# Four stacked cross-attention layers, the last three with RMS-normalised queries

A Trainium2 kernel in raw Bass, and a series of changes to it. Each change is traced through the code, then its result is given.

The batch of 128 is handled as 32 groups of four, and each group passes through layer 0 (16 heads of width 64) and layers 1 to 3 (16 heads of width 8). Tables of time slots, sorted by `g * PERIOD + slot`, fix the order in which each engine issues its steps, so several groups are in flight over rotating buffers such as `QT[s]`, `E[s][u]` and `inv[s]`. TensorE does the matmuls and transposes into eight PSUM banks, ScalarE copies results out and computes the exponentials, the Vector engine does maxima, subtractions, sums, reciprocals, residual adds and the "ms" inverse root, and GpSimd adds the bias and normalises. A `Signal` numbers the increments of one semaphore in issue order, and `Engine.wait_ge` waits for the count of a named event, leaving out a wait whose count that engine has already met.

## The inputs

The reference program's inputs, by name, type and shape:

~~~text
x: float32 [128, 64, 128]
ctx_2048: float32 [128, 64, 256]
mask_S_fk1: float32 [64]
mask_S_fk0: float32 [64]
L0_xattn_Wq: float32 [128, 1024]
L0_xattn_Wk: float32 [256, 1024]
L0_xattn_Wv: float32 [256, 1024]
L0_xattn_Wo: float32 [1024, 128]
L0_xattn_bo: float32 [128]
L0_xattn_token_indices_A: int32 [2]
L0_xattn_token_indices_B: int32 [2]
L1_xattn_wq: float32 [128, 128]
L1_xattn_wk: float32 [256, 32]
L1_xattn_wv: float32 [256, 32]
L1_xattn_wo: float32 [128, 128]
L1_xattn_norm_w: float32 [128]
L2_xattn_wq: float32 [128, 128]
L2_xattn_wk: float32 [256, 32]
L2_xattn_wv: float32 [256, 32]
L2_xattn_wo: float32 [128, 128]
L2_xattn_norm_w: float32 [128]
L3_xattn_wq: float32 [128, 128]
L3_xattn_wk: float32 [256, 32]
L3_xattn_wv: float32 [256, 32]
L3_xattn_wo: float32 [128, 128]
L3_xattn_norm_w: float32 [128]
~~~

## The kernel

This version passes the check below.

~~~python
from contextlib import ExitStack
import numpy as np
import concourse.bass as bass
from concourse import mybir
ALU = mybir.AluOpType
ACT = mybir.ActivationFunctionType
F32 = mybir.dt.float32
BF16 = mybir.dt.bfloat16
I32 = mybir.dt.int32
AX = mybir.AxisListType.X
B, S, C, CT = 128, 64, 128, 256
G = 4
T = G * S
NG = B // G
NP = G // 2
NS = 3
NC = 3
NK = 3
NV = 3
NVB = 5
NK3 = 3
EPS = 1e-5
SCALE8 = float(np.float32(1.0) / np.sqrt(8).astype(np.float32))
CUBE = 0.375
PERIOD = 49.059999999999704
PE_TIME = {
    "cT": {0: (0,)},
    "k": {0: (12.98, 18.65, 23.14, 43.68)},
    "v": {0: (32.53, 40.51, 45.03, 55.41)},
    "k3": {0: (62.78,)},
    "v3": {0: (88.3,)},
    "xT": {0: (60.47,)},
    "q0": {0: (74.93, 76.4, 79.76, 79.3)},
    "s": {0: (87.5, 84.62), 1: (123.91, 123.39), 2: (158.56, 158.34), 3: (197.05, 196.54)},
    "t": {0: (103.15, 101.88, 103.76, 102.13),
          1: (141.75, 146.62, 140.92, 147.12),
          2: (179.62, 181.95, 180.42, 181.76),
          3: (221.32, 215.61, 218.39, 211.66)},
    "pv0": {0: (106.06, 106.79)},
    "wo0": {0: (111.43,)},
    "xt": {1: (114.43,), 2: (152.99,), 3: (190.43,)},
    "q": {1: (120.7,), 2: (154.97,), 3: (192.8,)},
    "pv": {1: (149.89,), 2: (185.99,), 3: (222.09,)},
    "wo": {1: (152.03,), 2: (187.67,), 3: (225.66,)},
}
ACT_TIME = {
    "cT": {0: (1.81,)},
    "k": {0: (10.6, 20.07, 23.55, 45.85)},
    "v": {0: (36, 42.66, 46.13, 57.45)},
    "k3": {0: (64.77,)},
    "v3": {0: (88.42,)},
    "xT": {0: (63.96,)},
    "q0": {0: (79, 79.5, 80.81, 79.73)},
    "exp": {0: (89.49, 94.53, 99.22, 94.43),
            1: (132.07, 136.78, 127.8, 131.63),
            2: (161.67, 172.56, 161.29, 169.87),
            3: (210.29, 206.64, 203.49, 205.52)},
    "et": {0: (102.77, 102.15, 103.74, 102.61),
           1: (142.78, 147.69, 142.08, 148.09),
           2: (180.61, 185.8, 180.73, 185.51),
           3: (219.52, 216.48, 216.9, 216.12)},
    "pv0": {0: (107.75, 108.68)},
    "x2": {1: (115.55,), 2: (153.48,), 3: (189.61,)},
    "xt": {1: (117.44,), 2: (153.34,), 3: (190.81,)},
    "q": {1: (120.19,), 2: (156.01,), 3: (196.02,)},
    "pv": {1: (149.34,), 2: (185.91,), 3: (223.43,)},
}
DVE_TIME = {
    "max": {0: (88.68, 89.46, 85.23, 85.02),
            1: (126.87, 129.87, 122.56, 125.91),
            2: (161.48, 164.32, 159.39, 164.82),
            3: (199.66, 199.76, 196.55, 199.14)},
    "sub": {0: (89.29, 92.14, 89.2, 92.13),
            1: (128.61, 131.02, 124.6, 126.27),
            2: (162.23, 167.99, 161.55, 166.66),
            3: (202.27, 203.32, 202.25, 203.01)},
    "sum": {0: (93, 96.54, 99.15, 97.07),
            1: (131.6, 138.45, 129.7, 131.58),
            2: (167.1, 175.32, 166.89, 170.42),
            3: (213.54, 209.34, 204.94, 208.39)},
    "rcp": {0: (95.72, 97.87, 101.39, 98.07),
            1: (135.01, 138.9, 130.69, 141.67),
            2: (172.92, 176.12, 167.47, 175.3),
            3: (215.66, 211.41, 207.49, 208.57)},
    "wo0": {0: (116.85,)},
    "ssq": {1: (117.85,), 2: (155.71,), 3: (192.61,)},
    "ms": {1: (121.3,), 2: (157.35,), 3: (194.1,)},
    "wo": {1: (151.63,), 2: (189.03,), 3: (227.73,)},
}
POOL_TIME = {
    "xb": {0: (65.79,)},
    "nrm": {0: (97.82, 98.76, 102.99, 99.91),
            1: (136.49, 142.23, 132.46, 143.07),
            2: (173.83, 175.61, 169.51, 174.51),
            3: (215.59, 209.69, 202.58, 209.52)},
}
SP_TIME = {
    "cT": {0: (98.8,)},
    "kr": {1: (77.48,), 2: (83.46,), 3: (96.16,)},
    "xT": {0: (132.03,)},
    "st": {0: (233.76,)},
}
ON_ACT = ("xT", "q0", "pv0", "xt", "q", "pv", "cT", "k", "v", "v3", "k3")
ON_DVE = ("wo0", "wo")
def steps(table):
    timed = [(g * PERIOD + slot, kind, g, l, u) for g in range(NG) for kind, layers in table.items()
             for l, slots in layers.items() for u, slot in enumerate(slots)]
    return [st for _, *st in sorted(timed)]
PE_ORDER, ACT_ORDER, DVE_ORDER, POOL_ORDER = (
    [tuple(st) for st in steps(table)] for table in (PE_TIME, ACT_TIME, DVE_TIME, POOL_TIME))
SP_ORDER = [tuple(st) for st in steps(SP_TIME)]
class Signal:
    def __init__(self, ctx, nc, name, events, inc=1):
        self.name, self.sem = name, ctx.enter_context(nc.semaphore(name))
        self.value = {ev: inc * (i + 1) for i, ev in enumerate(events)}
class Engine:
    def __init__(self, e):
        self.e, self.met = e, {}
    def wait_ge(self, signal, *events):
        v = max(signal.value[ev] for ev in events)
        if self.met.get(signal.name, 0) < v:
            self.met[signal.name] = v
            self.e.wait_ge(signal.sem, v)
def xattn_kernel(nc, t):
    with ExitStack() as ctx:
        def sb(name, shape, dt=F32):
            return ctx.enter_context(nc.sbuf_tensor(name, shape, dt))
        def of(order, *kinds):
            return [st for st in order if st[0] in kinds]
        def signal(name, events, inc=1):
            return Signal(ctx, nc, name, events, inc)
        banks = [ctx.enter_context(nc.psum_tensor(f"bank{i}", [128, 512], F32)) for i in range(8)]
        ident = sb("ident", [128, 128])
        wq0 = sb("wq0", [128, 1024])
        wk0 = sb("wk0", [128, 2, 1024])
        wv0 = sb("wv0", [128, 2, 1024])
        wo0 = sb("wo0", [128, 8, 128])
        bo = sb("bo", [128, C])
        nw = sb("nw", [128, 3])
        wqs = sb("wqs", [128, 3, 128])
        wks = sb("wks", [128, 2, 3, 32])
        wvs = sb("wvs", [128, 2, 3, 32])
        wos = sb("wos", [128, 3, 128])
        BV = sb("BV", [128, 128], BF16)
        BI = sb("BI", [128, 512], BF16)
        xin = [sb(f"xin{s}", [128, NP, C]) for s in range(NS)]
        xN = [sb(f"xN{s}", [128, NP, C]) for s in range(NS)]
        xT = [sb(f"xT{s}", [128, T]) for s in range(NS)]
        inv = [sb(f"inv{s}", [128, NP]) for s in range(NS)]
        nt = [sb(f"nt{s}", [128, 4, NP]) for s in range(NS)]
        QT = [sb(f"QT{s}", [128, 8, T]) for s in range(NS)]
        E = [[sb(f"E{s}_{u}", [128, 512]) for u in range(4)] for s in range(NS)]
        stat = [[sb(f"st{s}_{u}", [128, 24]) for u in range(4)] for s in range(NS)]
        cin = [sb(f"cin{i}", [128, NP, CT]) for i in range(3)]
        cT = [sb(f"cT{i}", [128, 2, T]) for i in range(NC)]
        VB = [sb(f"VB{i}", [128, G, 6 * 48]) for i in range(NVB)]
        K3 = [sb(f"K3{i}", [96, T]) for i in range(NK3)]
        KB = [[sb(f"KB{l}_{i}", [128, 4 * T]) for i in range(2)] for l in range(3)]
        KT = [sb(f"KT{i}", [128, 8, T]) for i in range(NK)]
        V = [sb(f"V{i}", [128, NP, 1024]) for i in range(NV)]
        x_r = t["x"].rearrange("(n p b) s c -> n (b s) p c", p=NP, b=2)
        c_r = t["ctx_2048"].rearrange("(n p b) s c -> n (b s) p c", p=NP, b=2)
        o_r = t["out"].rearrange("(n p b) s c -> n (b s) p c", p=NP, b=2)
        def heads(ap):
            return ap.rearrange("p (h k) -> p h k", k=64)
        def wide(ap):
            return ap.rearrange("p (h a) -> p h a", a=1).to_broadcast([128, 8, 64])
        bank_of, before = {}, {}
        for n, st in enumerate(of(PE_ORDER, "s")):
            bank_of[st] = banks[2 * (n % 2):2 * (n % 2) + 2]
            before[st] = of(PE_ORDER, "s")[n - 2:n - 1] if n >= 2 else []
        held, n = [None] * 4, 0
        for st in of(PE_ORDER, *ON_ACT, *ON_DVE, "t"):
            at = [(n + i) % 4 for i in range(2 if st[0] == "pv0" else 1)]
            n += len(at)
            before[st] = [held[i] for i in at if held[i]]
            bank_of[st] = [banks[4 + i] for i in at] if st[0] == "pv0" else banks[4 + at[0]]
            for i in at:
                held[i] = st
        l_ident = signal("l_ident", ["ident"], 16)
        l_wq, l_wk, l_wv = (signal(n, [n], 16) for n in ("l_wq", "l_wk", "l_wv"))
        l_sm = signal("l_sm", range(17), 16)
        l_b = signal("l_b", range(5), 16)
        l_bias = signal("l_bias", range(24), 16)
        l_x = [signal(f"l_x{s}", range(s, NG, NS), 16) for s in range(NS)]
        l_c = [signal(f"l_c{i}", range(i, NG, 3), 16) for i in range(3)]
        s_o = [signal(f"s_o{s}", range(s, NG, NS), 16) for s in range(NS)]
        l_kb = [[signal(f"l_kb{l}_{i}", [(g, n) for g in range(i, NG, 2) for n in range(16)], 16) for i in range(2)]
                for l in range(3)]
        g_zero = signal("g_zero", ["BV", "BI", "KB", *range(NVB)])
        g_xb = signal("g_xb", of(POOL_ORDER, "xb"))
        g_nrm = signal("g_nrm", of(POOL_ORDER, "nrm"))
        d_setup = signal("d_setup", range(40))
        d_w = signal("d_w", range(3))
        p_ev = signal("p_ev", of(PE_ORDER, *ON_ACT, *ON_DVE))
        p_s = signal("p_s", of(PE_ORDER, "s"))
        p_t = signal("p_t", of(PE_ORDER, "t"))
        a_ev = signal("a_ev", of(ACT_ORDER, *ON_ACT))
        a_x2 = signal("a_x2", of(ACT_ORDER, "x2"))
        a_exp = signal("a_exp", of(ACT_ORDER, "exp"))
        a_et = signal("a_et", of(ACT_ORDER, "et"))
        d_ev = signal("d_ev", of(DVE_ORDER, *ON_DVE))
        d_inv = signal("d_inv", [(*st[1:], i) for st in of(DVE_ORDER, "ms") for i in range(10)])
        d_ssq = signal("d_ssq", of(DVE_ORDER, "ssq"))
        d_max = signal("d_max", of(DVE_ORDER, "max"))
        d_sub = signal("d_sub", of(DVE_ORDER, "sub"))
        d_sum = signal("d_sum", of(DVE_ORDER, "sum"))
        d_rcp = signal("d_rcp", of(DVE_ORDER, "rcp"))
        scratch = QT[-1][0:1, :, :].rearrange("p j n -> p (j n)")
        at = [0]
        def tmp(words, pattern=None, dt=F32, **dims):
            ap = scratch[:, at[0]:at[0] + words]
            at[0] += words
            ap = ap if dt == F32 else ap.bitcast(dt)
            return ap.rearrange(pattern, **dims) if pattern else ap
        idx, idf, neg, iota = tmp(4, dt=I32), tmp(4), tmp(4), tmp(64)
        mk = tmp(128, "p (k n) -> p k n", k=2)
        eq = tmp(256, "p (k n) -> p k n", k=4)
        inn = tmp(192, "p (k n) -> p k n", k=3)
        vv = tmp(128, "p (k n) -> p k n", k=2)
        vb = tmp(192, "p (i k n) -> p i k n", dt=BF16, i=3, k=2)
        vrow = tmp(384, "p (i k b n) -> p i k b n", dt=BF16, i=3, k=2, b=2)
        irow = tmp(512, "p (k j n) -> p k j n", dt=BF16, k=2, j=8)
        def sync_program(e):
            w = Engine(e)
            e.dma_start(ident[:, :], t["c_ident"]).then_inc(l_ident.sem, 16)
            e.dma_start(xin[0][:, :, :], x_r[0]).then_inc(l_x[0].sem, 16)
            e.dma_start(cin[0][:, :, :], c_r[0]).then_inc(l_c[0].sem, 16)
            e.dma_start(wq0[:, :], t["L0_xattn_Wq"]).then_inc(l_wq.sem, 16)
            e.dma_start(wk0[:, :, :], t["L0_xattn_Wk"].rearrange("(k p) n -> p k n", p=128)).then_inc(l_wk.sem, 16)
            e.dma_start(wv0[:, :, :], t["L0_xattn_Wv"].rearrange("(k p) n -> p k n", p=128)).then_inc(l_wv.sem, 16)
            for l in range(3):
                n = f"L{l + 1}_xattn_"
                e.dma_start(wqs[:, l, :], t[n + "wq"]).then_inc(l_sm.sem, 16)
                e.dma_start(wks[:, :, l, :], t[n + "wk"].rearrange("(k p) n -> p k n", p=128)).then_inc(l_sm.sem, 16)
                e.dma_start(wvs[:, :, l, :], t[n + "wv"].rearrange("(k p) n -> p k n", p=128)).then_inc(l_sm.sem, 16)
                e.dma_start(wos[:, l, :], t[n + "wo"]).then_inc(l_sm.sem, 16)
                e.dma_start(nw[:, l:l + 1], t[n + "norm_w"].rearrange("(c a) -> c a", a=1)).then_inc(l_sm.sem, 16)
            row = t["L0_xattn_bo"]
            e.dma_start(bo[:, :], bass.AP(row.tensor, row.offset, [[0, 128], [1, C]])).then_inc(l_sm.sem, 16)
            e.dma_start(wo0[:, :, :], t["L0_xattn_Wo"].rearrange("(j p) n -> p j n", p=128)).then_inc(l_sm.sem, 16)
            for s in range(1, NS):
                e.dma_start(xin[s][:, :, :], x_r[s]).then_inc(l_x[s].sem, 16)
            for i in range(1, 3):
                e.dma_start(cin[i][:, :, :], c_r[i]).then_inc(l_c[i].sem, 16)
            e.dma_start(idx[:, 0:2], t["L0_xattn_token_indices_A"].rearrange("(a n) -> a n", a=1)).then_inc(l_b.sem, 16)
            e.dma_start(idx[:, 2:4], t["L0_xattn_token_indices_B"].rearrange("(a n) -> a n", a=1)).then_inc(l_b.sem, 16)
            e.dma_start(iota[:, :], t["c_iota"]).then_inc(l_b.sem, 16)
            e.dma_start(mk[:, 0, :], t["mask_S_fk1"].rearrange("(a n) -> a n", a=1)).then_inc(l_b.sem, 16)
            e.dma_start(mk[:, 1, :], t["mask_S_fk0"].rearrange("(a n) -> a n", a=1)).then_inc(l_b.sem, 16)
            w.wait_ge(d_setup, setup_steps - 1)
            w.wait_ge(g_zero, "BI")
            for half in range(2):
                for k in range(2):
                    for i in range(3):
                        r = 64 * half + 3 * k + i
                        e.dma_start(BV[r:r + 1, :], vrow[:, i, k, :, :].rearrange("a b n -> a (b n)")
                                    ).then_inc(l_bias.sem, 16)
                        e.dma_start(BI[r:r + 1, :], irow[:, k, :, :].rearrange("a b n -> a (b n)")
                                    ).then_inc(l_bias.sem, 16)
            for kind, g, l, u in SP_ORDER:
                s = g % NS
                if kind == "xT" and g + NS < NG:
                    w.wait_ge(d_ev, ("wo0", g, 0, 0))
                    e.dma_start(xin[s][:, :, :], x_r[g + NS]).then_inc(l_x[s].sem, 16)
                elif kind == "cT" and g + 3 < NG:
                    w.wait_ge(p_ev, ("cT", g, 0, 0))
                    e.dma_start(cin[g % 3][:, :, :], c_r[g + 3]).then_inc(l_c[g % 3].sem, 16)
                elif kind == "kr":
                    w.wait_ge(a_ev, ("k3", g, 0, 0))
                    w.wait_ge(g_zero, "KB")
                    if g >= 2:
                        w.wait_ge(p_s, ("s", g - 2, l, 0), ("s", g - 2, l, 1))
                    for r in range(4):
                        for i in range(4):
                            to, src = 32 * r + 8 * i, 32 * (l - 1) + 8 * i
                            e.dma_start(KB[l - 1][g % 2][to:to + 8, T * i:T * i + T], K3[g % NK3][src:src + 8, :]
                                        ).then_inc(l_kb[l - 1][g % 2].sem, 16)
                elif kind == "st":
                    w.wait_ge(d_ev, ("wo", g, 3, 0))
                    e.dma_start(o_r[g], xN[s][:, :, :]).then_inc(s_o[s].sem, 16)
            for g in range(NG - NS, NG):
                w.wait_ge(s_o[g % NS], g)
        def gpsimd_program(e):
            w = Engine(e)
            e.memset(BV[:, :], 0.0).then_inc(g_zero.sem, 1)
            e.memset(BI[:, :], 0.0).then_inc(g_zero.sem, 1)
            for l in range(3):
                for i in range(2):
                    m = e.memset(KB[l][i][:, :], 0.0)
            m.then_inc(g_zero.sem, 1)
            for i in range(NVB):
                e.memset(VB[i][:, :, :], 0.0).then_inc(g_zero.sem, 1)
            w.wait_ge(l_sm, 16)
            for kind, g, l, u in POOL_ORDER:
                s = g % NS
                if kind == "xb":
                    w.wait_ge(p_ev, ("xT", g, 0, 0))
                    e.tensor_tensor(xin[s][:, :, :], xin[s][:, :, :],
                                    bo[:, :].rearrange("p (a c) -> p a c", a=1).to_broadcast([128, NP, C]), ALU.add
                                    ).then_inc(g_xb.sem, 1)
                elif kind == "nrm":
                    E3 = heads(E[s][u][:, :])
                    w.wait_ge(d_rcp, ("rcp", g, l, u))
                    e.tensor_tensor(E3, E3, wide(stat[s][u][:, 16:24]), ALU.mult).then_inc(g_nrm.sem, 1)
        def tensor_program(e):
            w = Engine(e)
            def to_rows(bank, lo, src, st):
                m = e.transpose(bank[:, lo:lo + 128], src, ident[:, :])
                if st:
                    m.then_inc(p_ev.sem, 1)
            w.wait_ge(l_ident, "ident")
            for st in PE_ORDER:
                kind, g, l, u = st
                s, bank = g % NS, bank_of[st]
                for old in before[st]:
                    if kind == "s":
                        w.wait_ge(d_sub, ("sub", *old[1:3], 2 * old[3]), ("sub", *old[1:3], 2 * old[3] + 1))
                    elif old[0] == "t":
                        w.wait_ge(a_et, ("et", *old[1:]))
                    elif old[0] in ON_ACT:
                        w.wait_ge(a_ev, old)
                    else:
                        w.wait_ge(d_ev, old)
                cTg, KTg, Vg, VBg = cT[g % NC], KT[g % NK], V[g % NV], VB[g % NVB]
                if kind == "cT":
                    w.wait_ge(l_c[g % 3], g)
                    for k in range(2):
                        for p in range(NP):
                            to_rows(bank, T * k + 128 * p, cin[g % 3][:, p, 128 * k:128 * k + 128],
                                    k == 1 and p == NP - 1)
                elif kind == "k":
                    w.wait_ge(a_ev, ("cT", g, 0, 0))
                    w.wait_ge(l_wk, "l_wk")
                    for jj in range(2):
                        j = 2 * u + jj
                        for k in range(2):
                            m = e.matmul(bank[:, T * jj:T * jj + T], wk0[:, k, 128 * j:128 * j + 128], cTg[:, k, :],
                                         start=(k == 0), stop=(k == 1))
                    m.then_inc(p_ev.sem, 1)
                elif kind == "v":
                    w.wait_ge(a_ev, ("cT", g, 0, 0))
                    w.wait_ge(l_wv, "l_wv")
                    p, half = u // 2, u % 2
                    for k in range(2):
                        m = e.matmul(bank[:, :], cTg[:, k, 128 * p:128 * p + 128],
                                     wv0[:, k, 512 * half:512 * half + 512], start=(k == 0), stop=(k == 1))
                    m.then_inc(p_ev.sem, 1)
                elif kind == "v3":
                    w.wait_ge(a_ev, ("cT", g, 0, 0))
                    w.wait_ge(l_sm, 16)
                    for p in range(NP):
                        for k in range(2):
                            m = e.matmul(bank[:, 96 * p:96 * p + 96], cTg[:, k, 128 * p:128 * p + 128],
                                         wvs[:, k, :, :].rearrange("p l n -> p (l n)"), start=(k == 0), stop=(k == 1))
                    m.then_inc(p_ev.sem, 1)
                elif kind == "k3":
                    w.wait_ge(a_ev, ("cT", g, 0, 0))
                    w.wait_ge(l_sm, 16)
                    for k in range(2):
                        m = e.matmul(bank[0:96, 0:T], wks[:, k, :, :].rearrange("p l n -> p (l n)"), cTg[:, k, :],
                                     start=(k == 0), stop=(k == 1))
                    m.then_inc(p_ev.sem, 1)
                elif kind == "xT":
                    w.wait_ge(l_x[s], g)
                    for p in range(NP):
                        to_rows(bank, 128 * p, xin[s][:, p, :], p == NP - 1)
                elif kind == "q0":
                    w.wait_ge(a_ev, ("xT", g, 0, 0))
                    w.wait_ge(l_wq, "l_wq")
                    for jj in range(2):
                        j = 2 * u + jj
                        m = e.matmul(bank[:, T * jj:T * jj + T], wq0[:, 128 * j:128 * j + 128], xT[s][:, :],
                                     start=True, stop=True)
                    m.then_inc(p_ev.sem, 1)
                elif kind == "s" and l == 0:
                    w.wait_ge(l_bias, 23)
                    for b2 in range(2):
                        for h2 in range(2):
                            lo = 64 * h2
                            e.matmul(bank[h2][64 * b2:64 * b2 + 64, :], BV[lo:lo + 64, 64 * b2:64 * b2 + 64],
                                     BI[lo:lo + 64, :], start=True, stop=False, skip_group_check=True)
                    w.wait_ge(a_ev, *[("q0", g, 0, i) for i in range(4)])
                    w.wait_ge(a_ev, *[("k", g, 0, i) for i in range(4)])
                    for jj in range(4):
                        for b2 in range(2):
                            for par in range(2):
                                for h2 in range(2):
                                    lo, n, j, c = 64 * h2, 128 * u + 64 * b2, 2 * jj + par, 128 * jj + 64 * b2
                                    m = e.matmul(bank[h2][64 * par:64 * par + 64, c:c + 64],
                                                 QT[s][lo:lo + 64, j, n:n + 64], KTg[lo:lo + 64, j, n:n + 64],
                                                 start=False, stop=True, skip_group_check=True)
                    m.then_inc(p_s.sem, 1)
                elif kind == "s":
                    w.wait_ge(a_ev, ("q", g, l, 0))
                    w.wait_ge(l_kb[l - 1][g % 2], (g, 15))
                    for p in range(NP):
                        for b2 in range(2):
                            for i in range(2):
                                lo, b = 32 * (2 * u + i), 2 * p + b2
                                m = e.matmul(bank[i][64 * b2:64 * b2 + 64, 256 * p:256 * p + 256],
                                             QT[s][lo:lo + 32, 0, 64 * b:64 * b + 64],
                                             KB[l - 1][g % 2][lo:lo + 32, :].rearrange(
                                                 "p (g n) -> p g n", g=4)[:, :, 64 * b:64 * b + 64],
                                             start=True, stop=True)
                    m.then_inc(p_s.sem, 1)
                elif kind == "t":
                    w.wait_ge(g_nrm, ("nrm", g, l, u))
                    for k in range(4):
                        m = e.transpose(bank[:, 128 * k:128 * k + 128], E[s][u][:, 128 * k:128 * k + 128], ident[:, :])
                    m.then_inc(p_t.sem, 1)
                elif kind == "pv0":
                    w.wait_ge(a_et, ("et", g, 0, 2 * u), ("et", g, 0, 2 * u + 1))
                    w.wait_ge(a_ev, ("v", g, 0, 2 * u), ("v", g, 0, 2 * u + 1))
                    for j in range(8):
                        for h2 in range(2):
                            for b2 in range(2):
                                lo, h = 64 * b2, 2 * j + h2
                                m = e.matmul(bank[b2][64 * h2:64 * h2 + 64, 64 * j:64 * j + 64],
                                             Vg[lo:lo + 64, u, 64 * h:64 * h + 64],
                                             E[s][2 * u + h2][lo:lo + 64, 64 * j:64 * j + 64], start=True, stop=True)
                    m.then_inc(p_ev.sem, 1)
                elif kind == "wo0":
                    w.wait_ge(l_sm, 16)
                    w.wait_ge(a_ev, ("pv0", g, 0, 0), ("pv0", g, 0, 1))
                    for p in range(NP):
                        for j in range(8):
                            m = e.matmul(bank[:, 128 * p:128 * p + 128], QT[s][:, j, 128 * p:128 * p + 128],
                                         wo0[:, j, :], start=(j == 0), stop=(j == 7))
                    m.then_inc(p_ev.sem, 1)
                elif kind == "q":
                    w.wait_ge(a_ev, ("xt", g, l, 0))
                    w.wait_ge(d_w, 2)
                    m = e.matmul(bank[:, 0:T], wqs[:, l - 1, :], xT[s][:, :], start=True, stop=True)
                    m.then_inc(p_ev.sem, 1)
                elif kind == "xt":
                    w.wait_ge(d_ev, ("wo0" if l == 1 else "wo", g, l - 1, 0))
                    for p in range(NP):
                        to_rows(bank, 128 * p, xN[s][:, p, :], p == NP - 1)
                elif kind == "pv":
                    w.wait_ge(a_et, *[("et", g, l, i) for i in range(4)])
                    w.wait_ge(a_ev, ("v3", g, 0, 0))
                    for b in range(G):
                        for gp in range(2):
                            for r in range(4):
                                n, c = 256 * (b // 2) + 128 * gp + 64 * (b % 2), 96 * (l - 1) + 32 * gp
                                m = e.matmul(bank[32 * r:32 * r + 32, 64 * b:64 * b + 64], VBg[:, b, c:c + 32],
                                             E[s][r][:, n:n + 64], start=(gp == 0), stop=(gp == 1))
                    m.then_inc(p_ev.sem, 1)
                elif kind == "wo":
                    w.wait_ge(a_ev, ("pv", g, l, 0))
                    for p in range(NP):
                        m = e.matmul(bank[:, 128 * p:128 * p + 128], QT[s][:, 1, 128 * p:128 * p + 128],
                                     wos[:, l - 1, :], start=True, stop=True)
                    m.then_inc(p_ev.sem, 1)
        def scalar_program(e):
            w = Engine(e)
            for st in ACT_ORDER:
                kind, g, l, u = st
                s, bank = g % NS, bank_of.get(st)
                if kind == "cT":
                    w.wait_ge(p_ev, st)
                    if g >= NC:
                        w.wait_ge(p_ev, ("v3", g - NC, 0, 0), ("k3", g - NC, 0, 0), *[(k, g - NC, 0, i) for k in "kv" for i in range(4)])
                    e.copy(cT[g % NC][:, :, :].rearrange("p k n -> p (k n)"), bank[:, :]).then_inc(a_ev.sem, 1)
                elif kind == "k":
                    w.wait_ge(p_ev, st)
                    if g >= NK:
                        w.wait_ge(p_s, ("s", g - NK, 0, 0), ("s", g - NK, 0, 1))
                    e.copy(KT[g % NK][:, 2 * u:2 * u + 2, :].rearrange("p j n -> p (j n)"), bank[:, :]
                           ).then_inc(a_ev.sem, 1)
                elif kind == "v":
                    w.wait_ge(p_ev, st)
                    if g >= NV:
                        w.wait_ge(p_ev, ("pv0", g - NV, 0, 0), ("pv0", g - NV, 0, 1))
                    e.copy(V[g % NV][:, u // 2, 512 * (u % 2):512 * (u % 2) + 512], bank[:, :]).then_inc(a_ev.sem, 1)
                elif kind == "v3":
                    w.wait_ge(p_ev, st)
                    w.wait_ge(g_zero, NVB - 1)
                    if g >= NVB:
                        w.wait_ge(p_ev, ("pv", g - NVB, 3, 0))
                    for g2 in range(2):
                        for b2 in range(2):
                            m = e.copy(
                                VB[g % NVB][64 * g2:64 * g2 + 64, :, :].rearrange(
                                    "q (p b) (i c) -> q p b i c", b=2, c=48)[:, :, b2, :, 8 * g2:8 * g2 + 8],
                                bank[64 * b2:64 * b2 + 64, 0:96 * NP].rearrange(
                                    "q (p i g d) -> q p i g d", p=NP, i=6, g=2)[:, :, :, g2, :])
                    m.then_inc(a_ev.sem, 1)
                elif kind == "k3":
                    w.wait_ge(p_ev, st)
                    if g >= NK3:
                        for i in range(3):
                            w.wait_ge(l_kb[i][(g - NK3) % 2], (g - NK3, 15))
                    e.copy(K3[g % NK3][:, :], bank[0:96, 0:T]).then_inc(a_ev.sem, 1)
                elif kind == "xT":
                    w.wait_ge(p_ev, st)
                    if g >= NS:
                        w.wait_ge(p_ev, ("q", g - NS, 3, 0))
                    e.copy(xT[s][:, :], bank[:, 0:T]).then_inc(a_ev.sem, 1)
                elif kind == "q0":
                    w.wait_ge(p_ev, st)
                    w.wait_ge(l_bias, 23)
                    if g >= NS:
                        w.wait_ge(p_ev, ("wo", g - NS, 3, 0))
                        w.wait_ge(d_ssq, ("ssq", g - NS, 3, 0))
                    e.mul(QT[s][:, 2 * u:2 * u + 2, :].rearrange("p j n -> p (j n)"), bank[:, :], 0.125
                          ).then_inc(a_ev.sem, 1)
                elif kind == "exp":
                    w.wait_ge(d_sub, ("sub", g, l, u))
                    if l == 0:
                        e.activation(E[s][u][:, :], E[s][u][:, :], ACT.Exp, scale=1.0).then_inc(a_exp.sem, 1)
                    else:
                        w.wait_ge(d_inv, (g, l, 0, 9))
                        for p in range(NP):
                            m = e.activation(E[s][u][:, 256 * p:256 * p + 256], E[s][u][:, 256 * p:256 * p + 256],
                                             ACT.Exp, scale=inv[s][:, p:p + 1])
                        m.then_inc(a_exp.sem, 1)
                elif kind == "et":
                    w.wait_ge(p_t, ("t", g, l, u))
                    e.copy(E[s][u][:, :], bank_of["t", g, l, u][:, :]).then_inc(a_et.sem, 1)
                elif kind == "pv0":
                    w.wait_ge(p_ev, st)
                    for b2 in range(2):
                        n = 128 * u + 64 * b2
                        m = e.copy(QT[s][:, :, n:n + 64], bank[b2][:, :].rearrange("p (j n) -> p j n", j=8))
                    m.then_inc(a_ev.sem, 1)
                elif kind == "x2":
                    w.wait_ge(d_ev, ("wo0" if l == 1 else "wo", g, l - 1, 0))
                    if l == 1:
                        w.wait_ge(p_ev, ("wo0", g, 0, 0))
                    else:
                        w.wait_ge(d_ssq, ("ssq", g, l - 1, 0))
                    e.activation(QT[s][:, 2, :], xN[s][:, :, :].rearrange("p k c -> p (k c)"), ACT.Square
                                 ).then_inc(a_x2.sem, 1)
                elif kind == "xt":
                    w.wait_ge(p_ev, st)
                    w.wait_ge(p_ev, *([("q0", g, 0, i) for i in range(4)] if l == 1 else [("q", g, l - 1, 0)]))
                    e.copy(xT[s][:, :], bank[:, 0:T]).then_inc(a_ev.sem, 1)
                elif kind == "q":
                    w.wait_ge(p_ev, st)
                    e.copy(QT[s][:, 0, :], bank[:, 0:T]).then_inc(a_ev.sem, 1)
                elif kind == "pv":
                    w.wait_ge(p_ev, st)
                    e.copy(QT[s][:, 1, :], bank[:, 0:T]).then_inc(a_ev.sem, 1)
        def vector_setup(e, w):
            n = [0]
            def then(m):
                m.then_inc(d_setup.sem, 1)
                e.wait_ge(d_setup.sem, n[0] + 1)
                n[0] += 1
            w.wait_ge(l_b, 4)
            then(e.tensor_copy(idf[:, :], idx[:, :]))
            then(e.tensor_scalar(neg[:, :], idf[:, :], 0.0, 64.0, ALU.is_lt, ALU.mult))
            then(e.tensor_tensor(idf[:, :], idf[:, :], neg[:, :], ALU.add))
            for i in range(4):
                then(e.tensor_scalar(eq[:, i, :], iota[:, :], idf[:, i:i + 1], None, ALU.is_equal))
            then(e.tensor_tensor(inn[:, 0, :], eq[:, 0, :], eq[:, 1, :], ALU.max))
            then(e.tensor_tensor(inn[:, 1, :], eq[:, 2, :], eq[:, 3, :], ALU.max))
            then(e.tensor_tensor(inn[:, 2, :], inn[:, 0, :], inn[:, 1, :], ALU.mult))
            then(e.tensor_tensor(inn[:, 0, :], inn[:, 0, :], inn[:, 2, :], ALU.subtract))
            for i in range(8):
                then(e.tensor_copy(irow[:, :, i, :], inn[:, 0:2, :]))
            then(e.tensor_scalar(mk[:, :, :], mk[:, :, :], -1.0, 1.0, ALU.mult, ALU.add))
            then(e.tensor_scalar(vv[:, :, :], mk[:, :, :], -20.0, None, ALU.mult))
            for i in range(3):
                then(e.tensor_copy(vb[:, i, :, :], vv[:, :, :]))
                if i < 2:
                    then(e.tensor_tensor(vv[:, :, :], vv[:, :, :], vb[:, i, :, :], ALU.subtract))
            for b in range(2):
                then(e.tensor_copy(vrow[:, :, :, b, :], vb[:, :, :, :]))
            w.wait_ge(l_sm, 16)
            for l in range(3):
                e.tensor_scalar(wqs[:, l, :], wqs[:, l, :], nw[:, l:l + 1], CUBE * CUBE * SCALE8, ALU.mult, ALU.mult
                                ).then_inc(d_w.sem, 1)
            return n[0]
        setup_steps = 28
        def vector_program(e):
            w = Engine(e)
            assert vector_setup(e, w) == setup_steps
            w.wait_ge(l_ident, "ident")
            for st in DVE_ORDER:
                kind, g, l, u = st
                s, bank = g % NS, bank_of.get(st)
                if kind == "max":
                    w.wait_ge(p_s, ("s", g, l, u // 2))
                    if g >= NS and l == 0:
                        w.wait_ge(g_nrm, ("nrm", g - NS, 3, u))
                    e.tensor_reduce(stat[s][u][:, 0:8], heads(bank_of["s", g, l, u // 2][u % 2][:, :]), AX, ALU.max
                                    ).then_inc(d_max.sem, 1)
                elif kind == "sub":
                    w.wait_ge(d_max, ("max", g, l, u))
                    if g >= NS and l == 0:
                        w.wait_ge(p_ev, ("pv", g - NS, 3, 0))
                    e.tensor_tensor(heads(E[s][u][:, :]), heads(bank_of["s", g, l, u // 2][u % 2][:, :]), wide(stat[s][u][:, 0:8]),
                                    ALU.subtract).then_inc(d_sub.sem, 1)
                elif kind == "sum":
                    w.wait_ge(a_exp, ("exp", g, l, u))
                    e.tensor_reduce(stat[s][u][:, 8:16], heads(E[s][u][:, :]), AX, ALU.add).then_inc(d_sum.sem, 1)
                elif kind == "rcp":
                    w.wait_ge(d_sum, ("sum", g, l, u))
                    e.reciprocal(stat[s][u][:, 16:24], stat[s][u][:, 8:16]).then_inc(d_rcp.sem, 1)
                elif kind == "wo0":
                    w.wait_ge(p_ev, st)
                    w.wait_ge(g_xb, ("xb", g, 0, 0))
                    if g >= NS:
                        w.wait_ge(s_o[s], g - NS)
                    e.tensor_tensor(xN[s][:, :, :].rearrange("p k c -> p (k c)"), bank[:, 0:T],
                                    xin[s][:, :, :].rearrange("p k c -> p (k c)"), ALU.add).then_inc(d_ev.sem, 1)
                elif kind == "wo":
                    w.wait_ge(p_ev, st)
                    x_all = xN[s][:, :, :].rearrange("p k c -> p (k c)")
                    e.tensor_tensor(x_all, bank[:, 0:T], x_all, ALU.add).then_inc(d_ev.sem, 1)
                elif kind == "ssq":
                    w.wait_ge(a_x2, ("x2", g, l, 0))
                    if l == 1 and g >= NS:
                        w.wait_ge(d_inv, (g - NS, 3, 0, 9))
                    e.tensor_reduce(nt[s][:, 0, :], QT[s][:, 2, :].rearrange("p (k c) -> p k c", k=NP), AX, ALU.add
                                    ).then_inc(d_ssq.sem, 1)
                elif kind == "ms":
                    v, y, h, x = (nt[s][:, k, :] for k in range(4))
                    w.wait_ge(d_ssq, ("ssq", g, l, 0))
                    e.tensor_scalar(v, v, 1.0 / C, EPS, ALU.mult, ALU.add).then_inc(d_inv.sem, 1)
                    w.wait_ge(d_inv, (g, l, 0, 0))
                    e.tensor_scalar(y.bitcast(I32), v.bitcast(I32), -0.5, float(0x5F3759DF), ALU.mult, ALU.add
                                    ).then_inc(d_inv.sem, 1)
                    for i, scale, out in ((1, 1.0, y), (5, CUBE * CUBE, inv[s][:, :])):
                        w.wait_ge(d_inv, (g, l, 0, i))
                        e.tensor_tensor(x, y, y, ALU.mult).then_inc(d_inv.sem, 1)
                        w.wait_ge(d_inv, (g, l, 0, i + 1))
                        e.scalar_tensor_tensor(out=h, in0=x, scalar=scale, in1=v, op0=ALU.mult, op1=ALU.mult
                                               ).then_inc(d_inv.sem, 1)
                        w.wait_ge(d_inv, (g, l, 0, i + 2))
                        e.scalar_tensor_tensor(out=x, in0=h, scalar=-10.0 / 3.0, in1=h, op0=ALU.add, op1=ALU.mult
                                               ).then_inc(d_inv.sem, 1)
                        w.wait_ge(d_inv, (g, l, 0, i + 3))
                        e.scalar_tensor_tensor(out=out, in0=x, scalar=5.0, in1=y, op0=ALU.add, op1=ALU.mult
                                               ).then_inc(d_inv.sem, 1)
        block = ctx.enter_context(nc.Block())
        @block.sync
        def _(e):
            sync_program(e)
        @block.tensor
        def _(e):
            tensor_program(e)
        @block.scalar
        def _(e):
            scalar_program(e)
        @block.vector
        def _(e):
            vector_program(e)
        @block.gpsimd
        def _(e):
            gpsimd_program(e)
_INS = ["x", "ctx_2048", "mask_S_fk1", "mask_S_fk0", "L0_xattn_Wq", "L0_xattn_Wk", "L0_xattn_Wv", "L0_xattn_Wo",
        "L0_xattn_bo", "L0_xattn_token_indices_A", "L0_xattn_token_indices_B"] + [
    f"L{l}_xattn_{n}" for l in (1, 2, 3) for n in ("wq", "wk", "wv", "wo", "norm_w")]
def kernel(**inputs):
    import concourse.bacc as _bacc
    from concourse.bass_utils import run_bass_kernel_spmd as _run
    nc = _bacc.Bacc("TRN2", target_bir_lowering=False, num_devices=1)
    arrays, args = {}, {}
    def give(name, a):
        arrays[f"in_{name}"] = a
        args[name] = nc.dram_tensor(f"in_{name}", a.shape, mybir.dt.from_np(a.dtype), kind="ExternalInput").ap()
    for name in _INS:
        a = np.asarray(inputs[name])
        if name.endswith("_wq"):
            a = a.reshape(C, 4, 4, 8).transpose(0, 2, 1, 3).reshape(C, C)
        elif name.endswith("_wo"):
            a = a.reshape(4, 4, 8, C).transpose(1, 0, 2, 3).reshape(C, C)
        give(name, np.ascontiguousarray(a))
    rows = np.arange(128)
    give("c_ident", np.eye(128, dtype=np.float32))
    give("c_iota", np.arange(64, dtype=np.float32)[None, :])
    args["out"] = nc.dram_tensor("out_0", (B, S, C), F32, kind="ExternalOutput").ap()
    xattn_kernel(nc, args)
    r = _run(nc, [arrays], core_ids=[0])
    return r.results[0]["out_0"]
~~~

## The check

Each version is built for the chip and then run in the instruction-level simulator with its race detector on. The run must end, and the outputs must be finite and agree with the reference within bounds. A version can fail by a data race (a PSUM bank conflict among them), a semaphore race, a deadlock, NaN or inf, wrong values, a read of memory that it has not written, or a refusal by the build. The simulator fills memory that was never written with NaN and refuses most reads of bytes that still belong to an earlier tile.

## Change 1, to the kernel above

~~~diff
--- before.py
+++ after.py
@@ -89,6 +89,7 @@
 }
 POOL_TIME = {
     "xb": {0: (65.79,)},
+    "ms": {1: (121.3,), 2: (157.35,), 3: (194.1,)},
     "nrm": {0: (97.82, 98.76, 102.99, 99.91),
             1: (136.49, 142.23, 132.46, 143.07),
             2: (173.83, 175.61, 169.51, 174.51),
@@ -143,6 +144,7 @@
         wos = sb("wos", [128, 3, 128])
         BV = sb("BV", [128, 128], BF16)
         BI = sb("BI", [128, 512], BF16)
+        powers = sb("powers", [128, 2, NP])
         xin = [sb(f"xin{s}", [128, NP, C]) for s in range(NS)]
         xN = [sb(f"xN{s}", [128, NP, C]) for s in range(NS)]
         xT = [sb(f"xT{s}", [128, T]) for s in range(NS)]
@@ -189,6 +191,8 @@
                 for l in range(3)]
         g_zero = signal("g_zero", ["BV", "BI", "KB", *range(NVB)])
         g_xb = signal("g_xb", of(POOL_ORDER, "xb"))
+        g_ms = signal("g_ms", of(POOL_ORDER, "ms"))
+        g_inv = signal("g_inv", of(POOL_ORDER, "ms"))
         g_nrm = signal("g_nrm", of(POOL_ORDER, "nrm"))
         d_setup = signal("d_setup", range(40))
         d_w = signal("d_w", range(3))
@@ -200,7 +204,6 @@
         a_exp = signal("a_exp", of(ACT_ORDER, "exp"))
         a_et = signal("a_et", of(ACT_ORDER, "et"))
         d_ev = signal("d_ev", of(DVE_ORDER, *ON_DVE))
-        d_inv = signal("d_inv", [(*st[1:], i) for st in of(DVE_ORDER, "ms") for i in range(10)])
         d_ssq = signal("d_ssq", of(DVE_ORDER, "ssq"))
         d_max = signal("d_max", of(DVE_ORDER, "max"))
         d_sub = signal("d_sub", of(DVE_ORDER, "sub"))
@@ -285,6 +288,8 @@
             w = Engine(e)
             e.memset(BV[:, :], 0.0).then_inc(g_zero.sem, 1)
             e.memset(BI[:, :], 0.0).then_inc(g_zero.sem, 1)
+            e.memset(powers[:, 0, :], C * EPS)
+            e.memset(powers[:, 1, :], -0.5)
             for l in range(3):
                 for i in range(2):
                     m = e.memset(KB[l][i][:, :], 0.0)
@@ -292,7 +297,8 @@
             for i in range(NVB):
                 e.memset(VB[i][:, :, :], 0.0).then_inc(g_zero.sem, 1)
             w.wait_ge(l_sm, 16)
-            for kind, g, l, u in POOL_ORDER:
+            for st in POOL_ORDER:
+                kind, g, l, u = st
                 s = g % NS
                 if kind == "xb":
                     w.wait_ge(p_ev, ("xT", g, 0, 0))
@@ -303,6 +309,13 @@
                     E3 = heads(E[s][u][:, :])
                     w.wait_ge(d_rcp, ("rcp", g, l, u))
                     e.tensor_tensor(E3, E3, wide(stat[s][u][:, 16:24]), ALU.mult).then_inc(g_nrm.sem, 1)
+                elif kind == "ms":
+                    w.wait_ge(d_ssq, ("ssq", g, l, 0))
+                    if l == 1 and g >= NS:
+                        w.wait_ge(a_exp, *[("exp", g - NS, 3, i) for i in range(4)])
+                    e.tensor_tensor(nt[s][:, 1, :], nt[s][:, 0, :], powers[:, 0, :], ALU.add).then_inc(g_ms.sem, 1)
+                    w.wait_ge(g_ms, st)
+                    e.tensor_tensor(inv[s][:, :], nt[s][:, 1, :], powers[:, 1, :], ALU.pow).then_inc(g_inv.sem, 1)
         def tensor_program(e):
             w = Engine(e)
             def to_rows(bank, lo, src, st):
@@ -511,7 +524,7 @@
                     if l == 0:
                         e.activation(E[s][u][:, :], E[s][u][:, :], ACT.Exp, scale=1.0).then_inc(a_exp.sem, 1)
                     else:
-                        w.wait_ge(d_inv, (g, l, 0, 9))
+                        w.wait_ge(g_inv, ('ms', g, l, 0))
                         for p in range(NP):
                             m = e.activation(E[s][u][:, 256 * p:256 * p + 256], E[s][u][:, 256 * p:256 * p + 256],
                                              ACT.Exp, scale=inv[s][:, p:p + 1])
@@ -571,7 +584,7 @@
                 then(e.tensor_copy(vrow[:, :, :, b, :], vb[:, :, :, :]))
             w.wait_ge(l_sm, 16)
             for l in range(3):
-                e.tensor_scalar(wqs[:, l, :], wqs[:, l, :], nw[:, l:l + 1], CUBE * CUBE * SCALE8, ALU.mult, ALU.mult
+                e.tensor_scalar(wqs[:, l, :], wqs[:, l, :], nw[:, l:l + 1], SCALE8 * C ** .5, ALU.mult, ALU.mult
                                 ).then_inc(d_w.sem, 1)
             return n[0]
         setup_steps = 28
@@ -614,28 +627,9 @@
                 elif kind == "ssq":
                     w.wait_ge(a_x2, ("x2", g, l, 0))
                     if l == 1 and g >= NS:
-                        w.wait_ge(d_inv, (g - NS, 3, 0, 9))
+                        w.wait_ge(g_inv, ('ms', g - NS, 3, 0))
                     e.tensor_reduce(nt[s][:, 0, :], QT[s][:, 2, :].rearrange("p (k c) -> p k c", k=NP), AX, ALU.add
                                     ).then_inc(d_ssq.sem, 1)
-                elif kind == "ms":
-                    v, y, h, x = (nt[s][:, k, :] for k in range(4))
-                    w.wait_ge(d_ssq, ("ssq", g, l, 0))
-                    e.tensor_scalar(v, v, 1.0 / C, EPS, ALU.mult, ALU.add).then_inc(d_inv.sem, 1)
-                    w.wait_ge(d_inv, (g, l, 0, 0))
-                    e.tensor_scalar(y.bitcast(I32), v.bitcast(I32), -0.5, float(0x5F3759DF), ALU.mult, ALU.add
-                                    ).then_inc(d_inv.sem, 1)
-                    for i, scale, out in ((1, 1.0, y), (5, CUBE * CUBE, inv[s][:, :])):
-                        w.wait_ge(d_inv, (g, l, 0, i))
-                        e.tensor_tensor(x, y, y, ALU.mult).then_inc(d_inv.sem, 1)
-                        w.wait_ge(d_inv, (g, l, 0, i + 1))
-                        e.scalar_tensor_tensor(out=h, in0=x, scalar=scale, in1=v, op0=ALU.mult, op1=ALU.mult
-                                               ).then_inc(d_inv.sem, 1)
-                        w.wait_ge(d_inv, (g, l, 0, i + 2))
-                        e.scalar_tensor_tensor(out=x, in0=h, scalar=-10.0 / 3.0, in1=h, op0=ALU.add, op1=ALU.mult
-                                               ).then_inc(d_inv.sem, 1)
-                        w.wait_ge(d_inv, (g, l, 0, i + 3))
-                        e.scalar_tensor_tensor(out=out, in0=x, scalar=5.0, in1=y, op0=ALU.add, op1=ALU.mult
-                                               ).then_inc(d_inv.sem, 1)
         block = ctx.enter_context(nc.Block())
         @block.sync
         def _(e):
~~~

The change moves the "ms" step from the Vector engine to GpSimd as an add and a pow using a new buffer powers, and rescales wqs. Two things are to be checked: whether the memsets of powers are ordered before the GpSimd instructions that read it, and whether the new inv[s] and the new wqs factor together give the reference scale of the scores.

`e.memset(powers[:, 0, :], C * EPS)` and `e.memset(powers[:, 1, :], -0.5)` stand on GpSimd ahead of the loop whose "ms" branch reads `powers`. Writes and reads both cover partitions 0 to 127. The new memsets carry no increment, so `g_zero` keeps eight increments for eight events. `w.wait_ge(g_ms, st)` separates the add from the pow, and "exp" waits for `g_inv`. Before `inv[s]` is overwritten, layer 1 waits on `a_exp` for the four layer 3 "exp" steps of group g - NS. In layers 2 and 3 the wait on `d_ssq` follows, through "x2", "wo" and "pv", the "exp" steps of the layer before.

With v = ssq/C + EPS, the add gives ssq + C·EPS = C·v, and the power -0.5 gives `inv[s]` = rsqrt(v)/sqrt(C). `wqs` now carries `SCALE8 * C ** .5` = 0.3536 × 11.31 = 4.0. The roots of C cancel, leaving SCALE8·rsqrt(v), the 1/sqrt(8) scale of a normalised query. The earlier pair, rsqrt(v)/CUBE² and CUBE²·SCALE8, has this same product.

Verdict: it passes the check.

Result: the version passed the check.

## Change 2, to the kernel above

~~~diff
--- before.py
+++ after.py
@@ -571,7 +571,7 @@
                 then(e.tensor_copy(vrow[:, :, :, b, :], vb[:, :, :, :]))
             w.wait_ge(l_sm, 16)
             for l in range(3):
-                e.tensor_scalar(wqs[:, l, :], wqs[:, l, :], nw[:, l:l + 1], CUBE * CUBE * SCALE8, ALU.mult, ALU.mult
+                e.tensor_scalar(wqs[:, l, :], wqs[:, l, :], nw[:, l:l + 1], SCALE8 * C ** .5, ALU.mult, ALU.mult
                                 ).then_inc(d_w.sem, 1)
             return n[0]
         setup_steps = 28
~~~

The change replaces the factor CUBE * CUBE * SCALE8, by which wqs is multiplied during setup, with SCALE8 * C ** .5. Two things are to be checked: whether the factor in wqs times the inv[s] that the "ms" step computes gives the reference scale of the scores, and whether the exponentials in layers 1 to 3 agree with the reference within bounds.

One pass in "ms" computes h = scale·v·y², x = (h - 10/3)·h and `out` = (x + 5)·y. The third-order step towards 1/sqrt(v) is y·(15 - 10h + 3h²)/8 = 0.375·y·(x + 5), so each pass leaves out one factor `CUBE` = 0.375. The first pass stores y1/CUBE. The second, with scale `CUBE * CUBE`, recovers h = v·y1² and writes `inv[s]` = rsqrt(v)/CUBE² = 7.111·rsqrt(v). `wqs` now carries the factor `SCALE8 * C ** .5` = 0.3536 × 11.31 = 4.0, without the CUBE² that cancels the 7.111. The product is 7.111 × 11.314 = 80.45 times SCALE8·rsqrt(v).

"exp" in layers 1 to 3 takes the score minus its row maximum and applies `scale=inv[s][:, p:p + 1]`. Exponents stay at or below 0 and each sum is at least 1, so everything is finite. A key 0.05 below the maximum, due a relative weight of 0.951, gets e^-4.02 = 0.018. The softmax is pushed far too strongly towards the largest key, and "pv" and "wo" carry wrong sums into `xN[s]` in three layers, so the output has wrong values.

Verdict: it gives wrong values.

Result: the version gave wrong values.

~~~text
output 0 (128, 64, 128): relative error 5.005e-02 (under 2e-2 is asked for); farthest at (1, 49, 53): 0.7208501100540161 for 1.0359270572662354
~~~

## Change 3, to the kernel above

~~~diff
--- before.py
+++ after.py
@@ -511,7 +511,7 @@
                     if l == 0:
                         e.activation(E[s][u][:, :], E[s][u][:, :], ACT.Exp, scale=1.0).then_inc(a_exp.sem, 1)
                     else:
-                        w.wait_ge(d_inv, (g, l, 0, 9))
+                        w.wait_ge(d_inv, (g, l, 0, 0))
                         for p in range(NP):
                             m = e.activation(E[s][u][:, 256 * p:256 * p + 256], E[s][u][:, 256 * p:256 * p + 256],
                                              ACT.Exp, scale=inv[s][:, p:p + 1])
~~~

The change makes "exp" in layers 1 to 3 wait for the first d_inv event of its "ms" step instead of the last. Two things are to be checked: whether the waits before "exp" order the final write of inv[s] ahead of its read as scale, and whether DVE_ORDER places each "ms" before every "sub" of the same group and layer.

`d_inv` counts ten events per "ms" step. Event 0 follows the write of v, and event 9 follows the `scalar_tensor_tensor` that writes `inv[s][:, :]`, so the new wait alone is met nine increments before that write. Ahead of it stands `w.wait_ge(d_sub, ("sub", g, l, u))`, and "sub" is issued after `w.wait_ge(d_max, ("max", g, l, u))`. The Trainium skill (PSUM — Partial Sum Buffer) calls the VectorE queue strict FIFO. Its page VectorE: DVE Perf Modes says that one intervening DVE op removes a later DVE op's stale read of a value just written. With "ms" ahead of both, "max" has finished before "sub" is issued, so even "sub" would read the new `inv[s]`, and "exp" runs only after "sub" has finished.

`DVE_TIME` puts "ms" at 121.3, 157.35 and 194.1 for layers 1, 2 and 3. The earliest "max" slots are 122.56, 159.39 and 196.55, and the earliest "sub" slots are 124.6, 161.55 and 202.25. All steps of one group add the same `g * PERIOD`, so the order holds in all 32 groups. Every "exp" reads the final `inv[s]`.

Verdict: it passes the check.

Result: the version passed the check.
